# A change to a kernel

A Trainium2 kernel in Tile for eight cores. Each change is traced through the code before it is run; then its result is given, and at the end why.

## The inputs

From the reference program:

~~~python
kernel_name = 'mk_xattn_ffn_d1_seqx_r8_1ece05'
~~~

The reference program's inputs, by name, type and shape, before any split over the cores:

~~~text
x: bfloat16 [16, 256, 128]
ctx_768: bfloat16 [16, 64, 96]
L0_xattn_Wq: bfloat16 [128, 128]
L0_xattn_bq: bfloat16 [128]
L0_xattn_Wk: bfloat16 [96, 128]
L0_xattn_bk: bfloat16 [128]
L0_xattn_Wv: bfloat16 [96, 128]
L0_xattn_bv: bfloat16 [128]
L0_xattn_Wo: bfloat16 [128, 128]
L0_xattn_bo: bfloat16 [128]
L0_ffn_gate_w: bfloat16 [64, 128]
L0_ffn_gate_bias: bfloat16 [64]
L0_ffn_eg_w: bfloat16 [64, 64, 128]
L0_ffn_eu_w: bfloat16 [64, 64, 128]
L0_ffn_ed_w: bfloat16 [64, 128, 64]
L0_ffn_sg_w: bfloat16 [128, 128]
L0_ffn_su_w: bfloat16 [128, 128]
L0_ffn_sd_w: bfloat16 [128, 128]
~~~

## The kernel

This version passes the check below.

~~~python
import contextlib
import ml_dtypes
import numpy as np
import concourse.bass as bass
from concourse import mybir
from concourse.libnrt import PhysicalAddress, get_dma_mask_from_physical, logical_to_physical_core_id
BF = mybir.dt.bfloat16
F32 = mybir.dt.float32
I32 = mybir.dt.int32
ACT = mybir.ActivationFunctionType
ALU = mybir.AluOpType
AX = mybir.AxisListType
ENG = mybir.EngineType
RG = [list(range(8))]
SHARD = ("core_a", "core_b", "hbm")
SCALE = 1.0 / float(np.sqrt(8.0))
NFIX = 8
NLATE = 32 - NFIX
POOL = (0, 1, 2, 3, 4)
CACT = (5, 6, 7)
NEX = 6
LIMIT = 60.0
SAFE = "the value is a sum of one-hot products with a table of valid offsets"
def input_shard_spec():
    return {
        "x": (SHARD, None, None),
        "ctx_768": (SHARD, None, None),
        "L0_ffn_eg_w": (SHARD, None, None),
        "L0_ffn_eu_w": (SHARD, None, None),
        "L0_ffn_ed_w": (SHARD, None, None),
    }
C_SEL, C_ONE, C_M4, C_IO, C_TL, C_TU, C_EC, C_H, C_END = 0, 256, 320, 324, 388, 452, 516, 518, 534
def _consts():
    c = np.zeros((128, C_END), np.float32)
    for r in range(4):
        for hh in range(4):
            pp, s2 = divmod(hh, 2)
            o = C_SEL + pp * 128 + s2 * 64
            c[32 * r + hh, o : o + 64] = -1.0
    for p in range(128):
        s2 = p // 64
        for pp in range(2):
            o = C_ONE + pp * 32 + pp * 16 + s2 * 8
            c[p, o : o + 8] = 1.0
        c[p, C_M4 + (p % 32) // 8] = 1.0
        c[p, C_H + p // 8] = 1.0
    c[:, C_IO : C_IO + 64] = np.arange(64)[None]
    e = np.arange(64)
    c[:64, C_TL : C_TL + 64] = e[None, :] < e[:, None]
    c[:64, C_TU : C_TU + 64] = e[:, None] < e[None, :]
    c[:64, C_EC] = 128 * e
    c[:, C_EC + 1] = 1.0
    return c.astype(ml_dtypes.bfloat16)
def bc(ap, dim, n):
    shape = list(ap.shape)
    shape[dim] = n
    return ap.broadcast_to(shape)
def kernel(tc, ins, outs):
    nc = tc.nc
    out = outs[0]
    const_d = nc.inline_tensor(_consts(), name="kconst")
    ident_d = nc.inline_tensor(np.eye(128).astype(ml_dtypes.bfloat16), name="kident")
    x, ctx = ins["x"], ins["ctx_768"]
    with tc.sbuf_pool(name="sb", bufs=1) as sb:
        nc.scalar.preload_act_table_set("natural_log_exp_and_others")
        xs = sb.tile([128, 2, 2, 128], BF, name="xs")
        gu_raw = sb.tile([128, 8, 128], BF, name="gu_raw")
        d_raw = sb.tile([128, 8, 64], BF, name="d_raw")
        ctx_s = sb.tile([128, 96], BF, name="ctx_s")
        cst = sb.tile([128, C_END], BF, name="cst")
        idt = sb.tile([128, 128], BF, name="idt")
        bqf = sb.tile([128, 1], F32, name="bqf")
        wq = sb.tile([128, 128], BF, name="wq")
        wk = sb.tile([96, 128], BF, name="wk")
        wv = sb.tile([96, 128], BF, name="wv")
        wo = sb.tile([128, 128], BF, name="wo")
        bqk = sb.tile([128, 2], BF, name="bqk")
        rows = sb.tile([1, 2, 128], BF, name="rows")
        sh_raw = sb.tile([128, 3, 128], BF, name="sh_raw")
        gw_raw = sb.tile([64, 128], BF, name="gw_raw")
        gb = sb.tile([128, 64], BF, name="gb")
        gbc = sb.tile([64, 1], BF, name="gbc")
        sp = nc.sync.dma_start
        sp(out=xs[:].rearrange("p b j h -> p b (j h)"), in_=x.rearrange("b (p j) h -> p b (j h)", j=2))
        sp(out=idt[:], in_=ident_d[:, :])
        sp(out=ctx_s[:], in_=ctx.rearrange("b s c -> (b s) c"))
        sp(out=wk[:], in_=ins["L0_xattn_Wk"][:, :])
        sp(out=wq[:], in_=ins["L0_xattn_Wq"][:, :])
        sp(out=gu_raw[0:64], in_=ins["L0_ffn_eg_w"].rearrange("e i h -> i e h"))
        sp(out=gu_raw[64:128], in_=ins["L0_ffn_eu_w"].rearrange("e i h -> i e h"))
        sp(out=wv[:], in_=ins["L0_xattn_Wv"][:, :])
        sp(out=d_raw[:], in_=ins["L0_ffn_ed_w"].rearrange("e h i -> h e i"))
        sp(out=wo[:], in_=ins["L0_xattn_Wo"][:, :])
        sp(out=rows[:, 1], in_=ins["L0_xattn_bo"].rearrange("(o p) -> o p", o=1))
        sp(out=gw_raw[:], in_=ins["L0_ffn_gate_w"][:, :])
        for i, n in enumerate(("sg", "su", "sd")):
            sp(out=sh_raw[:, i], in_=ins[f"L0_ffn_{n}_w"][:, :])
        po = nc.gpsimd.dma_start
        po(out=cst[:], in_=const_d[:, :])
        po(out=bqk[:, 1:2], in_=ins["L0_xattn_bk"].rearrange("(p o) -> p o", o=1))
        po(out=bqk[:, 0:1], in_=ins["L0_xattn_bq"].rearrange("(p o) -> p o", o=1))
        po(out=rows[:, 0], in_=ins["L0_xattn_bv"].rearrange("(o p) -> o p", o=1))
        po(out=gb[:], in_=bc(ins["L0_ffn_gate_bias"].rearrange("(o e) -> o e", o=1), 0, 128))
        po(out=gbc[:], in_=ins["L0_ffn_gate_bias"].rearrange("(p o) -> p o", o=1))
        ident = idt[:]
        eps = sb.tile([128, 1], F32, name="eps")
        nc.vector.memset(eps[:], 1e-5)
        zer = sb.tile([128, 512], BF, name="zer")
        nc.vector.memset(zer[:], 0.0)
        ones1 = sb.tile([1, 128], BF, name="ones1")
        nc.vector.memset(ones1[:], 1.0)
        vbd = sb.tile([128, 2, 8, 32], BF, name="vbd")
        nc.vector.memset(vbd[:], 0.0)
        combT = sb.tile([128, 512], BF, name="combT")
        nc.vector.memset(combT[64:128], 0.0)
        ex = sb.tile([128, NFIX, 2, 64], BF, name="ex")
        nc.vector.memset(ex[64:128], 0.0)
        exl = sb.tile([128, NEX, 2, 64], BF, name="exl")
        nc.vector.memset(exl[64:128], 0.0)
        prm2 = sb.tile([128, 48], BF, name="prm2")
        nc.vector.memset(prm2[64:128], 0.0)
        biasp = sb.tile([128, 64], F32, name="biasp")
        my_gu = sb.tile([128, 1024], BF, name="my_gu")
        my_d = sb.tile([128, 1024], BF, name="my_d")
        all_gu = sb.tile([128, 8, 1024], BF, name="all_gu")
        all_d = sb.tile([128, 8, 1024], BF, name="all_d")
        w_gu = sb.tile([128, NFIX, 2, 2, 64], BF, name="w_gu")
        w_gul = sb.tile([128, NLATE, 2, 2, 64], BF, name="w_gul")
        w_d = [sb.tile([128, 128], BF, name=f"w_d{j}") for j in range(NFIX)]
        w_dl = sb.tile([128, NLATE, 128], BF, name="w_dl")
        shT = sb.tile([128, 448], BF, name="shT")
        x2h = sb.tile([128, 512], BF, name="x2h")
        res = sb.tile([128, 512], BF, name="res")
        got = [sb.tile([128, 512], BF, name=f"got{r}") for r in range(1, 8)]
        cnt_i = sb.tile([1, 2], I32, name="cnt_i")
        late_i = sb.tile([1, 48], I32, name="late_i")
        rank = sb.tile([64, 1], F32, name="rank")
        agu = all_gu[:].rearrange("p r f -> p (r f)")
        ad = all_d[:].rearrange("p r f -> p (r f)")
        def gather_gu(w, off, j, s2):
            return nc.gpsimd.tensor_copy(w[:, j, :, s2], agu[:, bass.ds(off, 128)].rearrange("p (g i) -> p g i", g=2))
        def gather_d(w, off, j, s2):
            ps = slice(64 * s2, 64 * s2 + 64)
            return nc.gpsimd.tensor_copy((w[j][ps] if isinstance(w, list) else w[ps, j]), ad[ps, bass.ds(off, 128)])
        def fetch_d(w, off, j, s2):
            ps = slice(64 * s2, 64 * s2 + 64)
            return nc.sync.dma_start(out=(w[j][ps] if isinstance(w, list) else w[ps, j]), in_=ad[ps, bass.ds(off, 128)])
        with tc.psum_pool(name="px", bufs=1) as px, tc.sbuf_pool(name="sm", bufs=1) as sm, tc.manual_schedule(engines={ENG.PE, ENG.Activation, ENG.DVE, ENG.SP, ENG.Pool}):
            def ring(shape, dt, name):
                return px.tile(shape, dt, name=name, tag="s", bufs=4)
            def one(tag, shape, dt, name):
                return px.tile(shape, dt, name=name, tag=tag, bufs=1)
            V, A, T = nc.vector, nc.scalar, nc.tensor
            x2 = px.tile([128, 4, 128], F32, name="x2")
            x2f = x2[:].rearrange("p t h -> p (t h)")
            def half(b):
                return slice(256 * b, 256 * b + 256)
            def ln_tiles(n, name):
                return [sb.tile([128, n] + sfx, F32, name=k + name) for k, sfx in (("st", [6]), ("mv", [2]), ("rs", []))]
            def rstd(rs, mv):
                A.activation(rs[:], mv[:, :, 1], ACT.Ln, bias=eps[:])
                A.activation(rs[:], rs[:], ACT.Exp, scale=-0.5)
            def warm(tag, n, cols=512):
                junk = ring([128, 512], F32, "junk") if tag == "s" else one(tag, [128, 512], F32, "junk")
                for _ in range(n):
                    T.matmul(junk[:, 0:cols], zer[:, 0:128], zer[:, 0:cols], start=True, stop=True)
            xn = sb.tile([128, 4, 128], BF, name="xn")
            xT = sb.tile([128, 512], BF, name="xT")
            qT = sb.tile([128, 512], BF, name="qT")
            kT = sb.tile([128, 2, 64], BF, name="kT")
            cT = sb.tile([96, 2, 2, 64], BF, name="cT")
            kbd = sb.tile([128, 2, 4, 64], BF, name="kbd")
            ln1 = [ln_tiles(2, f"a{b}") for b in range(2)]
            xT_ps = [None, None]
            q_ps = [None, None]
            def stats(b):
                st, mv, _ = ln1[b]
                for j in range(2):
                    V.bn_stats(st[:, j], xs[:, b, j])
                for j in range(2):
                    V.bn_aggr(mv[:, j], st[:, j])
            def norm(b, j):
                _, mv, rs = ln1[b]
                V.tensor_scalar(xn[:, 2 * b + j], xs[:, b, j], mv[:, j, 0:1], rs[:, j : j + 1], ALU.subtract, ALU.mult)
            def x_T(b):
                xT_ps[b] = ring([128, 256], BF, "xT_ps")
                for j in range(2):
                    T.transpose(xT_ps[b][:, 128 * j : 128 * j + 128], xn[:, 2 * b + j], ident)
            def q_mm(b):
                q_ps[b] = ring([128, 256], F32, "q_ps")
                T.matmul(q_ps[b][:], wq[:], xT[:, half(b)], start=True, stop=True)
            def k_bd(b):
                (G if b else V).tensor_tensor(kbd[:, b], bc(kT[:, b].unsqueeze(1), 1, 4), bc(cst[:, C_M4 : C_M4 + 4].unsqueeze(2), 2, 64), ALU.mult)
            G = nc.gpsimd
            gbf = sb.tile([64, 1], F32, name="gbf")
            r_gt = sb.tile([64, 64], F32, name="r_gt")
            r_eq = sb.tile([64, 64], F32, name="r_eq")
            prm = sb.tile([64, 64], BF, name="prm")
            ix_i = sb.tile([1, 64], I32, name="ix_i")
            rk = sb.tile([64, 1], F32, name="rk")
            stack = contextlib.ExitStack()
            G.tensor_copy(bqf[:], bqk[:, 0:1])
            cc = stack.enter_context(tc.collective(replica_groups=RG, shared_outs=[all_gu[:], all_d[:]], sems=2))
            qk_m = sb.tile([128, 3], F32, name="qk_m")
            qk_b = sb.tile([128, 1], BF, name="qk_b")
            bnd = sb.tile([1, 1], F32, name="bnd")
            bnd_i = sb.tile([1, 1], I32, name="bnd_i")
            def amax(i, ap):
                V.tensor_reduce(qk_m[:, i : i + 1], ap, AX.X, ALU.max, apply_absolute_value=True)
            warm("moe", 6)
            stats(0)
            cT_ps = one("r", [96, 128], BF, "cT_ps")
            T.transpose(cT_ps[:], ctx_s[:], ident)
            rstd(*ln1[0][:0:-1])
            A.copy(cT[:], bc(cT_ps[:].rearrange("c (b s) -> c b s", b=2).unsqueeze(2), 2, 2))
            stats(1)
            rstd(*ln1[1][:0:-1])
            T.matmul(x2f, ident, xs[:].rearrange("p b j h -> p (b j h)"), start=True, stop=True, skip_group_check=True)
            k_ps = one("c", [128, 2, 64], F32, "k_ps")
            T.matmul(k_ps[:], wk[:], cT[:, :, 0], start=True, stop=True)
            A.activation(kT[:], k_ps[:], ACT.Identity, bias=bqk[:, 1:2])
            norm(0, 0)
            norm(0, 1)
            x_T(0)
            warm("moe", 1)
            norm(1, 0)
            V.tensor_copy(xT[:, half(0)], xT_ps[0][:])
            norm(1, 1)
            q_mm(0)
            x_T(1)
            A.activation(qT[:, half(0)], q_ps[0][:], ACT.Identity, bias=bqk[:, 0:1])
            k_bd(0)
            k_bd(1)
            G.tensor_copy(gbf[:], gbc[:])
            G.tensor_scalar(r_gt[:], gb[0:64], gbf[:], None, ALU.is_gt)
            G.tensor_scalar(r_eq[:], gb[0:64], gbf[:], None, ALU.is_equal)
            amax(2, kT[:].rearrange("p b s -> p (b s)"))
            V.tensor_copy(xT[:, half(1)], xT_ps[1][:])
            tp = one("moe", [128, 8, 128], BF, "tp")
            for e in range(8):
                T.transpose(tp[:, e], gu_raw[:, e], ident)
            q_mm(1)
            amax(0, qT[:, half(0)])
            V.tensor_scalar(qT[:, half(1)], q_ps[1][:], bqf[:], None, ALU.add)
            V.tensor_copy(my_gu[:], tp[:].rearrange("p e f -> p (e f)"))
            amax(1, qT[:, half(1)])
            V.scalar_tensor_tensor(qk_b[:], qk_m[:, 0:1], qk_m[:, 1:2], qk_m[:, 2:3], ALU.max, ALU.mult)
            pT = sb.tile([128, 2, 4, 2, 256], BF, name="pT")
            def scores_T(b, r, m=None):
                rr = slice(32 * r, 32 * r + 32)
                e_ps = ring([128, 2, 256], F32, "e_ps")
                for pp in range(2):
                    T.matmul(e_ps[:, pp], kbd[rr, b, 2 * pp : 2 * pp + 2].rearrange("p h k -> p (h k)"), qT[rr, half(b)], start=True, stop=m is None, tile_position=(32 * r, 0))
                    if m is not None:
                        T.matmul(e_ps[:, pp], cst[rr, C_SEL + 128 * pp : C_SEL + 128 * pp + 128], m[rr, half(b)], start=False, stop=True, tile_position=(32 * r, 0))
                A.activation(pT[:, b, r], e_ps[:], ACT.Exp, scale=SCALE)
            for r in range(3):
                scores_T(0, r)
            warm("r", 2)
            scores_T(0, 3)
            scores_T(1, 0)
            v_ps = one("c", [128, 2, 128], F32, "v_ps")
            for b in range(2):
                T.matmul(v_ps[:, b], cT[:, b].rearrange("c u s -> c (u s)"), wv[:], start=True, stop=False)
                T.matmul(v_ps[:, b], ones1[:], rows[:, 0], start=False, stop=True)
            cc.remote_dma_broadcast_einops(all_gu[:], my_gu[:], remote_sem=cc.sems[0], repeat="R p f -> S p R f")
            G.tensor_tensor(r_eq[:], r_eq[:], cst[0:64, C_TL : C_TL + 64], ALU.mult)
            G.tensor_tensor(r_eq[:], r_eq[:], r_gt[:], ALU.add)
            G.tensor_scalar(biasp[:], gb[:], 0.5, None, ALU.add)
            scores_T(1, 1)
            bd_ps = one("r", [1, 16], F32, "bd_ps")
            T.matmul(bd_ps[:, 0:16], qk_b[:], cst[:, C_H : C_H + 16], start=True, stop=True)
            def v_bd(b):
                vv = v_ps[:, b].rearrange("k (r q d) -> k r q d", r=4, q=4)
                vb = vbd[:, b].rearrange("k p c -> k (p c)").rearrange("k (r z) -> k r z", r=4)
                for s2 in range(2):
                    ps = slice(64 * s2, 64 * s2 + 64)
                    for pp in range(2):
                        o = pp * 48 + s2 * 8
                        V.tensor_copy(vb[ps, :, o : o + 8], vv[ps, :, 2 * pp + s2])
            scores_T(1, 2)
            scores_T(1, 3)
            tp2 = one("moe", [128, 8, 128], BF, "tp2")
            for e in range(8):
                for s2 in range(2):
                    T.transpose(tp2[64 * s2 : 64 * s2 + 64, e], d_raw[:, e], ident)
            v_bd(0)
            V.tensor_reduce(bnd[:], bd_ps[:, 0:16], AX.X, ALU.max)
            V.tensor_scalar(bnd_i[:], bnd[:], LIMIT / SCALE, None, ALU.is_gt)
            v_bd(1)
            sT_ps = one("r", [128, 448], BF, "sT_ps")
            for i in range(3):
                T.transpose(sT_ps[:, 128 * i : 128 * i + 128], sh_raw[:, i], ident)
            T.transpose(sT_ps[:, 384:448], gw_raw[:], idt[0:64, 0:64])
            _, (big,) = nc.values_load_multi_w_load_instructions(bnd_i[0:1, 0:1], min_val=0, max_val=1, skip_runtime_bounds_check_because=SAFE)
            with tc.If(big > 0):
                m_sb = sb.tile([128, 4, 4, 32], BF, name="m_sb")
                mT = sb.tile([128, 512], BF, name="mT")
                V.memset(m_sb[:], 0.0)
                for b in range(2):
                    for r in range(4):
                        rr = slice(32 * r, 32 * r + 32)
                        s_ps = ring([128, 2, 256], F32, "s_ps")
                        for j in range(2):
                            t = 2 * b + j
                            T.matmul(s_ps[:, j], qT[rr, 128 * t : 128 * t + 128], kbd[rr, b].rearrange("p h k -> p (h k)"), start=True, stop=True, tile_position=(32 * r, 0))
                        V.tensor_reduce(m_sb[:, 2 * b : 2 * b + 2, r, 0:4], s_ps[:].rearrange("p j (h k) -> p j h k", h=4), AX.X, ALU.max)
                    mT_ps = ring([128, 256], BF, "mT_ps")
                    for j in range(2):
                        T.transpose(mT_ps[:, 128 * j : 128 * j + 128], m_sb[:, 2 * b + j].rearrange("p r c -> p (r c)"), ident)
                    A.copy(mT[:, half(b)], mT_ps[:])
                    for r in range(4):
                        scores_T(b, r, mT)
            at = sb.tile([128, 512], BF, name="at")
            rd = sb.tile([128, 512], F32, name="rd")
            xn2 = sb.tile([128, 4, 128], BF, name="xn2")
            ln2 = [ln_tiles(2, f"b{b}") for b in range(2)]
            hold = {}
            def attend_mm(b):
                den_ps = ring([128, 256], F32, "den_ps")
                for pp in range(2):
                    for r in range(4):
                        T.matmul(den_ps[32 * r : 32 * r + 32], cst[:, C_ONE + 32 * pp : C_ONE + 32 * pp + 32], pT[:, b, r, pp], start=(pp == 0), stop=(pp == 1), tile_position=(0, 32 * r))
                return den_ps
            def attend_v(b):
                od_ps = one("c" if b == 0 else "moe", [128, 256], F32, "od_ps")
                for pp in range(2):
                    for r in range(4):
                        T.matmul(od_ps[32 * r : 32 * r + 32], vbd[:, b, 2 * r + pp], pT[:, b, r, pp], start=(pp == 0), stop=(pp == 1), tile_position=(0, 32 * r))
                return od_ps
            def attend_ln(b, den_ps):
                A.activation(rd[:, half(b)], den_ps[:], ACT.Ln)
            def attend_rd(b):
                A.activation(rd[:, half(b)], rd[:, half(b)], ACT.Exp, scale=-1.0)
            def attend(b, od_ps):
                V.tensor_tensor(at[:, half(b)], od_ps[:], rd[:, half(b)], ALU.mult)
            def x2_add(b):
                for t in (2 * b, 2 * b + 1):
                    T.matmul(x2[:, t], at[:, 128 * t : 128 * t + 128], wo[:], start=False, stop=True, skip_group_check=True)
            def ln2_stats(b):
                st, mv, rs = ln2[b]
                for j in range(2):
                    V.bn_stats(st[:, j], x2[:, 2 * b + j])
                for j in range(2):
                    V.bn_aggr(mv[:, j], st[:, j])
                rstd(rs, mv)
            def xn2_op(b, j):
                _, mv, rs = ln2[b]
                V.tensor_scalar(xn2[:, 2 * b + j], x2[:, 2 * b + j], mv[:, j, 0:1], rs[:, j : j + 1], ALU.subtract, ALU.mult)
            with stack:
                V.tensor_reduce(rank[:], r_eq[:], AX.X, ALU.add)
                V.tensor_scalar(prm[:], cst[0:64, C_IO : C_IO + 64], rank[:], None, ALU.is_equal)
                V.tensor_copy(my_d[:], tp2[:].rearrange("p e f -> p (e f)"))
                V.tensor_scalar(rk[:], rank[:], float(2 * NFIX), None, ALU.is_ge)
                A.copy(shT[:], sT_ps[:])
                den = [attend_mm(b) for b in range(2)]
                od = [attend_v(0)]
                od.append(attend_v(1))
                ix_ps = one("r", [1, 64], F32, "ix_ps")
                T.matmul(ix_ps[:], cst[0:64, C_EC : C_EC + 1], prm[:], start=True, stop=True)
                for b in range(2):
                    attend_ln(b, den[b])
                for b in range(2):
                    attend_rd(b)
                attend(0, od[0])
                for t in range(4):
                    T.matmul(x2[:, t], ones1[:], rows[:, 1], start=False, stop=True, skip_group_check=True)
                warm("s", 1)
                x2_add(0)
                attend(1, od[1])
                V.tensor_copy(ix_i[:], ix_ps[:])
                x2_add(1)
                ln2_stats(0)
                ln2_stats(1)
                xn2_op(0, 0)
                xn2_op(0, 1)
                xn2_op(1, 0)
                A.preload_act_table_set("silu_and_others")
                warm("c", 4)
                cc.remote_dma_broadcast_einops(all_d[:], my_d[:], remote_sem=cc.sems[1], repeat="R p f -> S p R f")
                nc.gpsimd.tensor_copy(ex[0:64], bc(prm[:, 0 : 2 * NFIX].rearrange("p (j s) -> p j s", s=2).unsqueeze(3), 3, 64))
                cc.wait_inc(cc.sems[0], 16, acquire=[all_gu[:]])
                cc.wait_inc(cc.sems[1], 16, acquire=[all_d[:]])
            th = sb.tile([128, 4, 64], F32, name="th")
            sc = sb.tile([128, 4, 64], F32, name="sc")
            gm = sb.tile([128, 4, 8], F32, name="gm")
            g8 = sb.tile([128, 4, 8], F32, name="g8")
            gk = sb.tile([128, 4, 8], F32, name="gk")
            ms = sb.tile([128, 4, 64], F32, name="ms")
            t8 = sb.tile([128, 4, 8], F32, name="t8")
            ssum = sb.tile([128, 4], F32, name="ssum")
            rsum = sb.tile([128, 4], F32, name="rsum")
            sel = sb.tile([128, 4, 64], F32, name="sel")
            comb = sb.tile([128, 4, 64], BF, name="comb")
            x2T = [None, None]
            def bt(b):
                return slice(2 * b, 2 * b + 2)
            def to_h(b):
                x2T[b] = ring([128, 256], BF, "x2T_ps")
                for j in range(2):
                    T.transpose(x2T[b][:, 128 * j : 128 * j + 128], xn2[:, 2 * b + j], ident)
            def logits(b):
                V.tensor_copy(x2h[:, half(b)], x2T[b][:])
                lg = one("c" if b == 0 else "moe", [128, 2, 64], F32, "lg")
                for j in range(2):
                    t = 2 * b + j
                    T.matmul(lg[:, j], x2h[:, 128 * t : 128 * t + 128], shT[:, 384:448], start=True, stop=True)
                A.activation(th[:, bt(b)], lg[:], ACT.Tanh, scale=0.5)
            def r_sc(b):
                V.scalar_tensor_tensor(sc[:, bt(b)], th[:, bt(b)], 0.5, bc(biasp[:].unsqueeze(1), 1, 2), ALU.mult, ALU.add)
            def r_gm(b):
                V.tensor_reduce(gm[:, bt(b)], sc[:, bt(b)].rearrange("p t (g e) -> p t g e", g=8), AX.X, ALU.max)
            def r_g8(b):
                for t in (2 * b, 2 * b + 1):
                    V.max(g8[:, t], gm[:, t])
            def r_gk(b):
                V.tensor_tensor(gk[:, bt(b)], gm[:, bt(b)], bc(g8[:, bt(b), 3:4], 2, 8), ALU.is_ge)
            def r_ms(b):
                V.tensor_tensor(ms[:, bt(b)].rearrange("p t (g e) -> p (t g) e", g=8), sc[:, bt(b)].rearrange("p t (g e) -> p (t g) e", g=8), bc(gk[:, bt(b)].rearrange("p t g -> p (t g)").unsqueeze(2), 2, 8), ALU.mult)
            def r_t8(b):
                for t in (2 * b, 2 * b + 1):
                    V.max(t8[:, t], ms[:, t])
            def r_sum(b):
                V.tensor_reduce(ssum[:, bt(b)], t8[:, bt(b), 0:6], AX.X, ALU.add)
            def r_sel(b):
                for t in (2 * b, 2 * b + 1):
                    V.scalar_tensor_tensor(sel[:, t], ms[:, t], t8[:, t, 5:6], ms[:, t], ALU.is_ge, ALU.mult)
            def r_eps(b):
                V.tensor_scalar(ssum[:, bt(b)], ssum[:, bt(b)], 1e-8, None, ALU.add)
            def r_rec(b):
                V.reciprocal(rsum[:, bt(b)], ssum[:, bt(b)])
            def r_comb(b):
                for t in (2 * b, 2 * b + 1):
                    V.tensor_scalar(comb[:, t], sel[:, t], rsum[:, t : t + 1], None, ALU.mult)
            def r_combT(b):
                cbT_ps = one("moe" if b else "r", [64, 256], BF, "cbT_ps")
                for j in range(2):
                    T.transpose(cbT_ps[:, 128 * j : 128 * j + 128], comb[:, 2 * b + j], ident)
                V.tensor_copy(combT[0:64, half(b)], cbT_ps[:])
            s_sb = [sm.tile([128, 512], BF, name=f"s_sb{i}") for i in range(NFIX + 2)]
            u_sb = [sm.tile([128, 512], BF, name=f"u_sb{i}") for i in range(NFIX + 1)]
            su_sb = [sm.tile([128, 512], BF, name=f"su_sb{i}") for i in range(NFIX)]
            c_sb = [sm.tile([128, 512], BF, name=f"c_sb{i}") for i in range(3)]
            cu_sb = [sm.tile([128, 512], BF, name=f"cu_sb{i}") for i in range(4)]
            h_sb = [sm.tile([128, 512], BF, name=f"h_sb{i}") for i in range(5)]
            h_sh = sm.tile([128, 512], BF, name="h_sh")
            g_t, u_t, c_t = {}, {}, {}
            def wgu(w, j, g):
                return w[:, j, g].rearrange("p s i -> p (s i)")
            def s_of(j):
                return s_sb[NFIX if j < 0 else j][:]
            def gu_mm(j, t, g):
                t[j] = ring([128, 512], F32, "gu_ps")
                T.matmul(t[j][:], shT[:, 128 * g : 128 * g + 128] if j < 0 else wgu(w_gu, j, g), x2h[:], start=True, stop=True)
            def g_mm(j):
                gu_mm(j, g_t, 0)
            def u_mm(j):
                gu_mm(j, u_t, 1)
            def silu(j):
                A.activation(s_of(j), g_t[j][:], ACT.Silu)
            def pre(j):
                g_mm(j)
                u_mm(j)
                evac(j)
            def evac(j):
                silu(j)
                A.copy(u_sb[j if j >= 0 else NFIX][:], u_t[j][:])
                if j in POOL:
                    nc.gpsimd.tensor_tensor(su_sb[j][:], u_sb[j][:], s_of(j), ALU.mult)
            def cmb(j):
                c_t[j] = ring([128, 512], F32, "c_ps") if j in CACT else one(("c", "moe", "c", "moe", "r")[j], [128, 512], F32, "c_ps")
                T.matmul(c_t[j][:], ex[:, j].rearrange("p s f -> p (s f)"), combT[:], start=True, stop=True)
                if j in CACT:
                    A.copy(c_sb[(j + 1) % 3][:], c_t[j][:])
            def hid(j):
                V.tensor_tensor(h_sb[j % 5][:], (c_sb[(j + 1) % 3] if j in CACT else c_t[j])[:], su_sb[j][:], ALU.mult)
            def gate(j):
                V.tensor_tensor(su_sb[j][:], u_sb[j][:], s_of(j), ALU.mult)
            def down(j):
                for t in range(4):
                    h = (h_sh if j < 0 else h_sb[j % 5])[:, 128 * t : 128 * t + 128]
                    T.matmul(x2[:, t], h, shT[:, 256:384] if j < 0 else w_d[j][:], start=False, stop=True, skip_group_check=True)
            _, offs_po = nc.values_load_multi_w_load_instructions(ix_i[0:1, 0 : 2 * NFIX], engines=[ENG.Pool], min_val=0, max_val=63 * 128, skip_runtime_bounds_check_because=SAFE)
            for s in range(2 * NFIX):
                gather_gu(w_gu, offs_po[s], s // 2, s % 2)
            _, offs_sp = nc.values_load_multi_w_load_instructions(ix_i[0:1, 0 : 2 * NFIX], engines=[ENG.SP], min_val=0, max_val=63 * 128, skip_runtime_bounds_check_because=SAFE)
            for j in range(NFIX):
                fetch_d(w_d, offs_sp[2 * j], j, 0)
            for j in range(6, NFIX):
                fetch_d(w_d, offs_sp[2 * j + 1], j, 1)
            to_h(0)
            xn2_op(1, 1)
            to_h(1)
            logits(0)
            logits(1)
            r_sc(0)
            r_gm(0)
            pre(-1)
            r_g8(0)
            r_sc(1)
            r_gk(0)
            r_gm(1)
            r_ms(0)
            r_g8(1)
            pre(0)
            r_t8(0)
            r_gk(1)
            r_sum(0)
            r_ms(1)
            r_sel(0)
            r_eps(0)
            r_t8(1)
            r_rec(0)
            pre(1)
            for j in range(3):
                gather_d(w_d, offs_po[2 * j + 1], j, 1)
            pre(2)
            r_sum(1)
            r_comb(0)
            r_sel(1)
            r_eps(1)
            r_rec(1)
            pre(3)
            r_combT(0)
            r_comb(1)
            pre(4)
            for j in range(3, 6):
                gather_d(w_d, offs_po[2 * j + 1], j, 1)
            r_combT(1)
            lt = one("r", [64, 64], F32, "lt")
            act_f = sb.tile([64, 1], F32, name="act_f")
            act_b = sb.tile([64, 1], BF, name="act_b")
            pos = sb.tile([64, 1], F32, name="pos")
            for t in range(4):
                T.matmul(lt[:, 0:1], comb[:, t], cst[:, C_EC + 1 : C_EC + 2], start=(t == 0), stop=(t == 3))
            g_mm(5)
            cmb(0)
            cmb(1)
            u_mm(5)
            evac(5)
            V.scalar_tensor_tensor(act_f[:], lt[:, 0:1], 0.0, rk[:], ALU.is_gt, ALU.mult)
            V.tensor_copy(act_b[:], act_f[:])
            V.tensor_tensor(h_sh[:], u_sb[NFIX][:], s_of(-1), ALU.mult)
            lp = one("r", [64, 64], F32, "lp")
            T.matmul(lp[:, 0:1], cst[0:64, C_TU : C_TU + 64], act_b[:], start=True, stop=True)
            hid(0)
            pre(6)
            cmb(2)
            hid(1)
            V.tensor_copy(pos[:], lp[:, 0:1])
            V.tensor_scalar(prm2[0:64], cst[0:64, C_IO : C_IO + 48], pos[:], act_f[:], ALU.is_equal, ALU.mult)
            pre(7)
            cmb(3)
            hid(2)
            li = one("r", [1, 64], F32, "li")
            T.matmul(li[:, 0:48], cst[0:64, C_EC : C_EC + 1], prm2[0:64], start=True, stop=True)
            T.matmul(li[:, 48:49], act_b[:], cst[0:64, C_EC + 1 : C_EC + 2], start=True, stop=True)
            cmb(5)
            gate(5)
            V.tensor_scalar(cnt_i[:, 0:1], li[:, 48:49], 1.0, None, ALU.max)
            V.tensor_copy(late_i[:], li[:, 0:48])
            down(-1)
            cmb(6)
            cmb(4)
            A.copy(exl[0:64], bc(prm2[0:64, 0 : 2 * NEX].rearrange("p (j s) -> p j s", s=2).unsqueeze(3), 3, 64))
            down(0)
            cmb(7)
            for j in range(3, NFIX):
                if j + 1 == NFIX:
                    _, (n,) = nc.values_load_multi_w_load_instructions(cnt_i[0:1, 0:1], min_val=1, max_val=48, skip_runtime_bounds_check_because=SAFE)
                if j < NFIX - 2:
                    down(j - 2)
                hid(j)
                if j < 5:
                    gate(j + 3)
            gp, up, cp = [None] * 2, [None] * 2, [None] * 2
            for i in range(2):
                gp[i], up[i] = ring([128, 512], F32, "g_l"), ring([128, 512], F32, "u_l")
                cp[i] = one("moe" if i else "c", [128, 512], F32, "c_l")
            sl = s_sb[NFIX:] + s_sb[:2]
            s_w, s_wd, s_pe, s_pc, s_a, s_cu, s_h, s_x2, s_done, s_hp = (tc.alloc_semaphore(n) for n in ("s_w", "s_wd", "s_pe", "s_pc", "s_a", "s_cu", "s_h", "s_x2", "s_done", "s_hp"))
            s_d = [tc.alloc_semaphore(f"s_d{i}") for i in range(8)]
            fin = [t[:] for t in (w_dl, w_gul, *w_d[4:], x2h, combT, all_gu, all_d, prm2, exl, x2, res, *h_sb, late_i, *gp, *up, *cp, *sl, *c_sb[:2], *cu_sb)]
            with tc.tile_critical(name="late", done={(s_done, 1): fin}):
                regs = {}
                def late_down(k, ts=range(4), sem=None, count=None):
                    nc.tensor.wait_ge(s_wd, k + 1)
                    nc.tensor.wait_ge(s_d[k % 8], 16 * (k // 8 + 1))
                    nc.tensor.wait_ge(sem or s_h, count or k + 1)
                    for t in ts:
                        m = nc.tensor.matmul(x2[:, t], h_sb[(NFIX + k) % 5][:, 128 * t : 128 * t + 128], w_dl[:, k], start=False, stop=True, skip_group_check=True)
                    return m
                def item_down(k):
                    late_down(k) if k >= 0 else down(NFIX + k)
                def late_h(k, parts=1, eng=nc.vector, sem=s_h):
                    eng.wait_ge(s_a, 2 * k + 2)
                    for i in range(parts):
                        eng.wait_ge(s_cu, k + 1 + (i if eng is nc.vector else 0))
                        cols = slice(512 // parts * i, 512 // parts * (i + 1))
                        eng.tensor_tensor(h_sb[(NFIX + k) % 5][:, cols], sl[k % 4][:, cols], cu_sb[k % 4][:, cols], ALU.mult).then_inc(sem, 1)
                def late_c(k):
                    c = cp[k % 2]
                    if k >= 2:
                        nc.tensor.wait_ge(s_a, 2 * k - 3)
                    if k < NEX:
                        m = nc.tensor.matmul(c[:], exl[:, k].rearrange("p s f -> p (s f)"), combT[:], start=True, stop=True)
                    else:
                        for s2 in range(2):
                            m = nc.tensor.matmul(c[64 * s2 : 64 * s2 + 64], bc(prm2[:, 2 * k + s2 : 2 * k + s2 + 1], 1, 64), combT[:], start=True, stop=True, tile_position=(0, 64 * s2))
                    m.then_inc(s_pc, 1)
                def late_pair(k):
                    b = k % 2
                    if k % 8 == 0:
                        for eng in (ENG.Pool, ENG.SP):
                            _, v = nc.values_load_multi_w_load_instructions(late_i[0:1, 2 * k : 2 * k + 16], engines=[eng], min_val=0, max_val=63 * 128, skip_runtime_bounds_check_because=SAFE)
                            regs.update({(eng, 2 * k + i): v[i] for i in range(16)})
                    if k % 2 == 0:
                        for i in (k, k + 1):
                            gather_gu(w_gul, regs[ENG.Pool, 2 * i], i, 0)
                            gather_gu(w_gul, regs[ENG.Pool, 2 * i + 1], i, 1).then_inc(s_w, 1)
                        nc.gpsimd.wait_ge(s_w, k + 2)
                        for i in (k, k + 1):
                            gather_d(w_dl, regs[ENG.Pool, 2 * i + 1], i, 1).then_inc(s_wd, 1)
                        nc.gpsimd.wait_ge(s_wd, k + 2)
                    if k >= 8:
                        nc.sync.wait_ge(s_pe, 2 * (k - 4) + 1)
                    fetch_d(w_dl, regs[ENG.SP, 2 * k], k, 0).then_inc(s_d[k % 8], 16)
                    if k == 0:
                        late_c(0)
                    nc.tensor.wait_ge(s_w, k + 1)
                    if k >= 2:
                        nc.tensor.wait_ge(s_a, 2 * k - 2)
                    nc.tensor.matmul(gp[b][:], wgu(w_gul, k, 0), x2h[:], start=True, stop=True).then_inc(s_pe, 1)
                    if k >= 2:
                        nc.tensor.wait_ge(s_cu, k - 1)
                    nc.tensor.matmul(up[b][:], wgu(w_gul, k, 1), x2h[:], start=True, stop=True).then_inc(s_pe, 1)
                    if k + 1 < NLATE:
                        late_c(k + 1)
                    item_down(k - 4)
                    nc.scalar.wait_ge(s_pc, k + 1)
                    if k >= 2:
                        nc.scalar.wait_ge(s_cu, k - 1)
                    nc.scalar.copy(c_sb[b][:], cp[b][:]).then_inc(s_a, 1)
                    nc.scalar.wait_ge(s_pe, 2 * k + 1)
                    if k >= 4:
                        nc.scalar.wait_ge(s_h, k - 3)
                    nc.scalar.activation(sl[k % 4][:], gp[b][:], ACT.Silu).then_inc(s_a, 1)
                def late_cu(k, parts=1):
                    nc.vector.wait_ge(s_a, 2 * k + 1)
                    nc.vector.wait_ge(s_pe, 2 * k + 2)
                    if k >= 4:
                        nc.vector.wait_ge(s_h, k - 3)
                    for i in range(parts):
                        cols = slice(512 // parts * i, 512 // parts * (i + 1))
                        nc.vector.tensor_tensor(cu_sb[k % 4][:, cols], up[k % 2][:, cols], c_sb[k % 2][:, cols], ALU.mult).then_inc(s_cu, 1)
                def last_down(k):
                    late_cu(k, 2)
                    if k:
                        late_h(k - 1, 2, eng=nc.gpsimd, sem=s_hp)
                    late_h(k, 2)
                    for i in (3, 2):
                        item_down(k - i)
                    if not k:
                        item_down(-1)
                    for i in range(2):
                        if k:
                            late_down(k - 1, (2 * i, 2 * i + 1), s_hp, i + 1)
                        m = late_down(k, (2 * i, 2 * i + 1), count=max(k, 1) + i)
                    m.then_inc(s_x2, 1)
                    nc.vector.wait_ge(s_x2, 1)
                    nc.vector.tensor_copy(res[:], x2f).then_inc(s_done, 1)
                def late(k):
                    late_pair(k)
                    if k + 1 == NLATE:
                        return last_down(k)
                    with nc.If(n <= 2 * (k + 1)):
                        last_down(k)
                    with nc.Else():
                        late_cu(k)
                        if k:
                            late_h(k - 1)
                        late(k + 1)
                    for eng in (nc.gpsimd, nc.tensor, nc.scalar, nc.vector, nc.sync):
                        eng.nop(nofuse=True)
                late(0)
            with tc.collective(replica_groups=RG, shared_outs=[t[:] for t in got], sems=7) as cc:
                for arm in tc.SwitchCoreId([ENG.Pool, ENG.SP, ENG.Activation]):
                    rank0 = arm.logical - arm.logical % 8
                    r = arm.logical - rank0
                    def mask(a, b):
                        return get_dma_mask_from_physical(*(logical_to_physical_core_id(rank0 + k, arm.node_id_4) for k in (a, b)))
                    if r:
                        pa = PhysicalAddress.from_phys(logical_to_physical_core_id(rank0, arm.node_id_4), node_id=arm.node_id_4)
                        cc.remote_dma(got[r - 1][:], res[:], remote_sem=cc.sems[r - 1], pid=pa.pnc, routing_id=pa.rid, dma_engine_mask=mask(r, 0))
                    else:
                        cc.wait_entry_barrier(synchronizes=[got[0][:]])
                        for k, eng in zip((0, 1, 4, 5, 2, 3, 6, 7), (nc.sync, nc.sync, nc.scalar, nc.scalar, nc.sync, nc.scalar, nc.sync, nc.scalar)):
                            if k:
                                cc.wait_inc(cc.sems[k - 1], mask(k, 0).bit_count(), acquire=[got[k - 1][:]])
                            eng.dma_start(
                                out=out[2 * k : 2 * k + 2].rearrange("b (p j) h -> p b (j h)", j=2),
                                in_=(got[k - 1] if k else res)[:].rearrange("p (b f) -> p b f", b=2))
~~~

## The check

Each version is built for the chip and then run in the instruction-level simulator with its race detector on. The run must end, and the outputs must be finite and agree with the reference within bounds. A version can fail by a data race, a semaphore race, a deadlock, NaN or inf, wrong values, a read of memory that it has not written, or a refusal by the build. The simulator fills memory that was never written with NaN and refuses most reads of bytes that still belong to an earlier tile. Tile gives a tile its slot at its first write; tiles of one tag take their slots in the order in which the code first writes them, while other ready work may be reordered; a deadlock over slots is found when the kernel is built. The race detector takes semaphore waits and drains, with what follows from them, as order. Queue order serves between TensorE's matmuls and transposes, except in the row-tile case below; on another engine it does not order a compute instruction's write after an earlier compute instruction's read, whatever the distance. It also counts as data races, when nothing orders them, two engines on one PSUM bank and 32-partition quadrant, reads included; two matmuls from different row tiles of one tiling mode into one bank and quadrant; and two Pool instructions in which different Q7 cores both read or both write the same 16 partitions, the cores being counted from each operand's start partition. A wait on an engine's compute instruction covers its earlier compute instructions. Most reads of SBUF or PSUM bytes last written under another tensor's name are refused, padding included.

## Change 1, to the kernel above

~~~diff
--- before.py
+++ after.py
@@ -151,8 +151,9 @@
             def one(tag, shape, dt, name):
                 return px.tile(shape, dt, name=name, tag=tag, bufs=1)
             V, A, T = nc.vector, nc.scalar, nc.tensor
-            x2 = px.tile([128, 4, 128], F32, name="x2")
-            x2f = x2[:].rearrange("p t h -> p (t h)")
+            x2s = [px.tile([128, 512], F32, name=f"x2_{i}") for i in range(2)]
+            def x2(t):
+                return x2s[t // 2][:, t % 2 * 128 : t % 2 * 128 + 128]
             def half(b):
                 return slice(256 * b, 256 * b + 256)
             def ln_tiles(n, name):
@@ -209,13 +210,16 @@
                 V.tensor_reduce(qk_m[:, i : i + 1], ap, AX.X, ALU.max, apply_absolute_value=True)
             warm("moe", 6)
             stats(0)
-            cT_ps = one("r", [96, 128], BF, "cT_ps")
+            cT_ps = one("moe", [96, 128], BF, "cT_ps")
             T.transpose(cT_ps[:], ctx_s[:], ident)
             rstd(*ln1[0][:0:-1])
             A.copy(cT[:], bc(cT_ps[:].rearrange("c (b s) -> c b s", b=2).unsqueeze(2), 2, 2))
             stats(1)
             rstd(*ln1[1][:0:-1])
-            T.matmul(x2f, ident, xs[:].rearrange("p b j h -> p (b j h)"), start=True, stop=True, skip_group_check=True)
+            def x2_init(i):
+                T.matmul(x2s[i][:, 256:512], zer[:, 0:128], zer[:, 0:256], start=True, stop=True, skip_group_check=True)
+                T.matmul(x2s[i][:, 0:256], ident, xs[:].rearrange("p b j h -> p (b j h)")[:, half(i)], start=True, stop=True, skip_group_check=True)
+            x2_init(1)
             k_ps = one("c", [128, 2, 64], F32, "k_ps")
             T.matmul(k_ps[:], wk[:], cT[:, :, 0], start=True, stop=True)
             A.activation(kT[:], k_ps[:], ACT.Identity, bias=bqk[:, 1:2])
@@ -256,7 +260,7 @@
                 A.activation(pT[:, b, r], e_ps[:], ACT.Exp, scale=SCALE)
             for r in range(3):
                 scores_T(0, r)
-            warm("r", 2)
+            warm("moe", 2)
             scores_T(0, 3)
             scores_T(1, 0)
             v_ps = one("c", [128, 2, 128], F32, "v_ps")
@@ -268,8 +272,8 @@
             G.tensor_tensor(r_eq[:], r_eq[:], r_gt[:], ALU.add)
             G.tensor_scalar(biasp[:], gb[:], 0.5, None, ALU.add)
             scores_T(1, 1)
-            bd_ps = one("r", [1, 16], F32, "bd_ps")
-            T.matmul(bd_ps[:, 0:16], qk_b[:], cst[:, C_H : C_H + 16], start=True, stop=True)
+            bd_ps = x2s[1][0:1, 480:496]
+            T.matmul(bd_ps, qk_b[:], cst[:, C_H : C_H + 16], start=False, stop=True, skip_group_check=True)
             def v_bd(b):
                 vv = v_ps[:, b].rearrange("k (r q d) -> k r q d", r=4, q=4)
                 vb = vbd[:, b].rearrange("k p c -> k (p c)").rearrange("k (r z) -> k r z", r=4)
@@ -285,13 +289,14 @@
                 for s2 in range(2):
                     T.transpose(tp2[64 * s2 : 64 * s2 + 64, e], d_raw[:, e], ident)
             v_bd(0)
-            V.tensor_reduce(bnd[:], bd_ps[:, 0:16], AX.X, ALU.max)
+            V.tensor_reduce(bnd[:], bd_ps, AX.X, ALU.max)
             V.tensor_scalar(bnd_i[:], bnd[:], LIMIT / SCALE, None, ALU.is_gt)
             v_bd(1)
-            sT_ps = one("r", [128, 448], BF, "sT_ps")
+            sT_ps = x2s[0][:, 256:480].bitcast(BF)
             for i in range(3):
                 T.transpose(sT_ps[:, 128 * i : 128 * i + 128], sh_raw[:, i], ident)
             T.transpose(sT_ps[:, 384:448], gw_raw[:], idt[0:64, 0:64])
+            T.matmul(x2s[0][:, 0:256], ident, xs[:].rearrange("p b j h -> p (b j h)")[:, half(0)], start=True, stop=True, skip_group_check=True)
             _, (big,) = nc.values_load_multi_w_load_instructions(bnd_i[0:1, 0:1], min_val=0, max_val=1, skip_runtime_bounds_check_because=SAFE)
             with tc.If(big > 0):
                 m_sb = sb.tile([128, 4, 4, 32], BF, name="m_sb")
@@ -336,39 +341,39 @@
                 V.tensor_tensor(at[:, half(b)], od_ps[:], rd[:, half(b)], ALU.mult)
             def x2_add(b):
                 for t in (2 * b, 2 * b + 1):
-                    T.matmul(x2[:, t], at[:, 128 * t : 128 * t + 128], wo[:], start=False, stop=True, skip_group_check=True)
+                    T.matmul(x2(t), at[:, 128 * t : 128 * t + 128], wo[:], start=False, stop=True, skip_group_check=True)
             def ln2_stats(b):
                 st, mv, rs = ln2[b]
                 for j in range(2):
-                    V.bn_stats(st[:, j], x2[:, 2 * b + j])
+                    V.bn_stats(st[:, j], x2(2 * b + j))
                 for j in range(2):
                     V.bn_aggr(mv[:, j], st[:, j])
                 rstd(rs, mv)
             def xn2_op(b, j):
                 _, mv, rs = ln2[b]
-                V.tensor_scalar(xn2[:, 2 * b + j], x2[:, 2 * b + j], mv[:, j, 0:1], rs[:, j : j + 1], ALU.subtract, ALU.mult)
+                V.tensor_scalar(xn2[:, 2 * b + j], x2(2 * b + j), mv[:, j, 0:1], rs[:, j : j + 1], ALU.subtract, ALU.mult)
             with stack:
                 V.tensor_reduce(rank[:], r_eq[:], AX.X, ALU.add)
                 V.tensor_scalar(prm[:], cst[0:64, C_IO : C_IO + 64], rank[:], None, ALU.is_equal)
                 V.tensor_copy(my_d[:], tp2[:].rearrange("p e f -> p (e f)"))
                 V.tensor_scalar(rk[:], rank[:], float(2 * NFIX), None, ALU.is_ge)
-                A.copy(shT[:], sT_ps[:])
+                A.copy(shT[:], sT_ps)
                 den = [attend_mm(b) for b in range(2)]
                 od = [attend_v(0)]
                 od.append(attend_v(1))
-                ix_ps = one("r", [1, 64], F32, "ix_ps")
-                T.matmul(ix_ps[:], cst[0:64, C_EC : C_EC + 1], prm[:], start=True, stop=True)
+                ix_ps = x2s[1][0:1, 256:320]
+                T.matmul(ix_ps, cst[0:64, C_EC : C_EC + 1], prm[:], start=False, stop=True, skip_group_check=True)
                 for b in range(2):
                     attend_ln(b, den[b])
                 for b in range(2):
                     attend_rd(b)
                 attend(0, od[0])
                 for t in range(4):
-                    T.matmul(x2[:, t], ones1[:], rows[:, 1], start=False, stop=True, skip_group_check=True)
+                    T.matmul(x2(t), ones1[:], rows[:, 1], start=False, stop=True, skip_group_check=True)
                 warm("s", 1)
                 x2_add(0)
                 attend(1, od[1])
-                V.tensor_copy(ix_i[:], ix_ps[:])
+                V.tensor_copy(ix_i[:], ix_ps)
                 x2_add(1)
                 ln2_stats(0)
                 ln2_stats(1)
@@ -433,7 +438,7 @@
                 for t in (2 * b, 2 * b + 1):
                     V.tensor_scalar(comb[:, t], sel[:, t], rsum[:, t : t + 1], None, ALU.mult)
             def r_combT(b):
-                cbT_ps = one("moe" if b else "r", [64, 256], BF, "cbT_ps")
+                cbT_ps = one("moe" if b else "c", [64, 256], BF, "cbT_ps")
                 for j in range(2):
                     T.transpose(cbT_ps[:, 128 * j : 128 * j + 128], comb[:, 2 * b + j], ident)
                 V.tensor_copy(combT[0:64, half(b)], cbT_ps[:])
@@ -468,7 +473,7 @@
                 if j in POOL:
                     nc.gpsimd.tensor_tensor(su_sb[j][:], u_sb[j][:], s_of(j), ALU.mult)
             def cmb(j):
-                c_t[j] = ring([128, 512], F32, "c_ps") if j in CACT else one(("c", "moe", "c", "moe", "r")[j], [128, 512], F32, "c_ps")
+                c_t[j] = ring([128, 512], F32, "c_ps") if j in CACT else one(("c", "moe", "c", "moe", "c")[j], [128, 512], F32, "c_ps")
                 T.matmul(c_t[j][:], ex[:, j].rearrange("p s f -> p (s f)"), combT[:], start=True, stop=True)
                 if j in CACT:
                     A.copy(c_sb[(j + 1) % 3][:], c_t[j][:])
@@ -479,7 +484,7 @@
             def down(j):
                 for t in range(4):
                     h = (h_sh if j < 0 else h_sb[j % 5])[:, 128 * t : 128 * t + 128]
-                    T.matmul(x2[:, t], h, shT[:, 256:384] if j < 0 else w_d[j][:], start=False, stop=True, skip_group_check=True)
+                    T.matmul(x2(t), h, shT[:, 256:384] if j < 0 else w_d[j][:], start=False, stop=True, skip_group_check=True)
             _, offs_po = nc.values_load_multi_w_load_instructions(ix_i[0:1, 0 : 2 * NFIX], engines=[ENG.Pool], min_val=0, max_val=63 * 128, skip_runtime_bounds_check_because=SAFE)
             for s in range(2 * NFIX):
                 gather_gu(w_gu, offs_po[s], s // 2, s % 2)
@@ -527,12 +532,12 @@
             for j in range(3, 6):
                 gather_d(w_d, offs_po[2 * j + 1], j, 1)
             r_combT(1)
-            lt = one("r", [64, 64], F32, "lt")
+            lt = x2s[1][0:64, 448:512]
             act_f = sb.tile([64, 1], F32, name="act_f")
             act_b = sb.tile([64, 1], BF, name="act_b")
             pos = sb.tile([64, 1], F32, name="pos")
             for t in range(4):
-                T.matmul(lt[:, 0:1], comb[:, t], cst[:, C_EC + 1 : C_EC + 2], start=(t == 0), stop=(t == 3))
+                T.matmul(lt[:, 0:1], comb[:, t], cst[:, C_EC + 1 : C_EC + 2], start=False, stop=(t == 3), skip_group_check=True)
             g_mm(5)
             cmb(0)
             cmb(1)
@@ -541,8 +546,8 @@
             V.scalar_tensor_tensor(act_f[:], lt[:, 0:1], 0.0, rk[:], ALU.is_gt, ALU.mult)
             V.tensor_copy(act_b[:], act_f[:])
             V.tensor_tensor(h_sh[:], u_sb[NFIX][:], s_of(-1), ALU.mult)
-            lp = one("r", [64, 64], F32, "lp")
-            T.matmul(lp[:, 0:1], cst[0:64, C_TU : C_TU + 64], act_b[:], start=True, stop=True)
+            lp = x2s[1][0:64, 384:448]
+            T.matmul(lp[:, 0:1], cst[0:64, C_TU : C_TU + 64], act_b[:], start=False, stop=True, skip_group_check=True)
             hid(0)
             pre(6)
             cmb(2)
@@ -552,9 +557,9 @@
             pre(7)
             cmb(3)
             hid(2)
-            li = one("r", [1, 64], F32, "li")
-            T.matmul(li[:, 0:48], cst[0:64, C_EC : C_EC + 1], prm2[0:64], start=True, stop=True)
-            T.matmul(li[:, 48:49], act_b[:], cst[0:64, C_EC + 1 : C_EC + 2], start=True, stop=True)
+            li = x2s[1][0:1, 320:384]
+            T.matmul(li[:, 0:48], cst[0:64, C_EC : C_EC + 1], prm2[0:64], start=False, stop=True, skip_group_check=True)
+            T.matmul(li[:, 48:49], act_b[:], cst[0:64, C_EC + 1 : C_EC + 2], start=False, stop=True, skip_group_check=True)
             cmb(5)
             gate(5)
             V.tensor_scalar(cnt_i[:, 0:1], li[:, 48:49], 1.0, None, ALU.max)
@@ -580,15 +585,15 @@
             sl = s_sb[NFIX:] + s_sb[:2]
             s_w, s_wd, s_pe, s_pc, s_a, s_cu, s_h, s_x2, s_done, s_hp = (tc.alloc_semaphore(n) for n in ("s_w", "s_wd", "s_pe", "s_pc", "s_a", "s_cu", "s_h", "s_x2", "s_done", "s_hp"))
             s_d = [tc.alloc_semaphore(f"s_d{i}") for i in range(8)]
-            fin = [t[:] for t in (w_dl, w_gul, *w_d[4:], x2h, combT, all_gu, all_d, prm2, exl, x2, res, *h_sb, late_i, *gp, *up, *cp, *sl, *c_sb[:2], *cu_sb)]
-            with tc.tile_critical(name="late", done={(s_done, 1): fin}):
+            fin = [t[:] for t in (w_dl, w_gul, *w_d[4:], x2h, combT, all_gu, all_d, prm2, exl, *x2s, res, *h_sb, late_i, *gp, *up, *cp, *sl, *c_sb[:2], *cu_sb)]
+            with tc.tile_critical(name="late", done={(s_done, 2): fin}):
                 regs = {}
                 def late_down(k, ts=range(4), sem=None, count=None):
                     nc.tensor.wait_ge(s_wd, k + 1)
                     nc.tensor.wait_ge(s_d[k % 8], 16 * (k // 8 + 1))
                     nc.tensor.wait_ge(sem or s_h, count or k + 1)
                     for t in ts:
-                        m = nc.tensor.matmul(x2[:, t], h_sb[(NFIX + k) % 5][:, 128 * t : 128 * t + 128], w_dl[:, k], start=False, stop=True, skip_group_check=True)
+                        m = nc.tensor.matmul(x2(t), h_sb[(NFIX + k) % 5][:, 128 * t : 128 * t + 128], w_dl[:, k], start=False, stop=True, skip_group_check=True)
                     return m
                 def item_down(k):
                     late_down(k) if k >= 0 else down(NFIX + k)
@@ -665,10 +670,11 @@
                     for i in range(2):
                         if k:
                             late_down(k - 1, (2 * i, 2 * i + 1), s_hp, i + 1)
-                        m = late_down(k, (2 * i, 2 * i + 1), count=max(k, 1) + i)
-                    m.then_inc(s_x2, 1)
+                        late_down(k, (2 * i, 2 * i + 1), count=max(k, 1) + i).then_inc(s_x2, 1)
                     nc.vector.wait_ge(s_x2, 1)
-                    nc.vector.tensor_copy(res[:], x2f).then_inc(s_done, 1)
+                    nc.vector.tensor_copy(res[:, half(0)], x2s[0][:, 0:256]).then_inc(s_done, 1)
+                    nc.scalar.wait_ge(s_x2, 2)
+                    nc.scalar.copy(res[:, half(1)], x2s[1][:, 0:256]).then_inc(s_done, 1)
                 def late(k):
                     late_pair(k)
                     if k + 1 == NLATE:
~~~

### Trace

1. Hunks in order.
   - `x2` splits into tiles `x2_0` and `x2_1`, each [128,512] F32. `x2(t)` picks tile t//2, columns t%2*128.
   - `cT_ps` moves from tag "r" to "moe". `x2_init(1)` writes zeros to columns 256:512, then xs to 0:256.
   - `warm("r", 2)` becomes "moe".
   - `bd_ps` becomes `x2s[1][0:1, 480:496]`, with start=False.
   - `sT_ps` becomes a BF view of `x2s[0][:, 256:480]`, followed by the xs matmul into `x2s[0][:, 0:256]`.
   - The residual, statistics and `down` accesses become `x2(t)`. `ix_ps` becomes `x2s[1][0:1, 256:320]`.
   - `cbT_ps` b=0 and `cmb(4)` move to "c".
   - `lt`, `lp` and `li` become `x2s[1]` columns 448, 384 and 320:369.
   - In the late block, s_x2 counts 2 and s_done counts 2. Scalar copies the second half of `res`.

2. PSUM space. Before: x2 1, "s" 4, "moe" 1, "r" 1, "c" 1, which is 8 banks. After: x2_0, x2_1, "s" 4, "moe", "c", again 8. A surviving "r" user would need a ninth. The old users were cT_ps, the two warms, bd, sT, ix, cbT(0), cmb(4), lt, lp and li, and each is rewritten in the diff. The total fits exactly.

3. Leftover names. `x2f` appeared in the initial matmul and in the final copy, both replaced. The old `x2[:, t]` sites were x2_add, ln2_stats, xn2_op, the bias loop, down and late_down, and all are now calls. The `fin` entry is `*x2s`. `ix_ps[:]` and `bd_ps[:, 0:16]` are adjusted, and lt, lp and li are sliced as APs. No name dangles.

4. Slots of "moe": could a tile be first written before its predecessor's last reader in program order? The sequence is junk(6), cT_ps, junk(1), tp, junk(2), tp2, od(1), lg(1), cbT(1), cmb1, cmb3, c_l.
   - cT_ps is read by `A.copy(cT[:], ...)` before `warm("moe", 1)`.
   - tp is read by the `my_gu` copy, which stands before the first `scores_T`, so `warm("moe", 2)` waits on V. V there waits at most on `q_mm(1)`, already ahead on the PE.
   - tp2 is read by `V.tensor_copy(my_d[:], ...)` before `attend_v(1)`.
   - cmb1 is read by hid(1) before cmb(3), and cmb3 by hid(3) before the late block.
   Every wait points backward, so no cycle arises.

5. Slots of "c": k_ps, v_ps, od(0), junk(4), lg(0), cbT(0), cmb0, cmb2, cmb4, c_l.
   - lg(0) is read by Tanh in `logits(0)`, long before `r_combT(0)`.
   - cbT(0) is copied out inside `r_combT(0)`, before `cmb(0)`.
   - hid(0) precedes cmb(2). hid(2) precedes the line `cmb(4)`.
   - hid(4) runs in the j loop, before the critical block writes cp[0].
   The new `cmb(4)` was the tight one, and `hid(2)` stands ahead of it.

6. Written bits in `x2s[1]`. The first matmul clears the bank and zeroes 256:512. The second, to 0:256 with start=True, clears the bank again and sets only 0:256. The Trainium skill's PSUM page says first_mm clears bits over the whole 2 KiB bank and leaves data. So 256:512 holds zeros with bits clear, and 0:256 holds xs with bits set. Later writes:
   - bd at 480:496 overwrites.
   - ix at 256:320 overwrites.
   - lt at 448: the t=0 matmul overwrites and sets the bit, t=1..3 add.
   - lp at 384 overwrites once.
   - li at 320:368 and at 368 overwrite once.
   The column ranges are disjoint, so per-quadrant bit setting hits no later writer. No later start=True or transpose targets this bank. Residual adds to 0:256 find set bits.

7. Written bits in `x2s[0]`. Only `x2_init(1)` is called; is bank 0 initialised? Four transposes write the BF view: 224 F32 columns give 448 BF columns, of which 0:384 and 384:448 are filled. Each run is even and starts on a word. The Trainium skill says such a transpose clears the bank's bits, so an earlier residual would have been lost. Here the xs matmul into 0:256 comes after them with start=True, restoring the bits. The transposed data stays readable for `A.copy(shT[:], sT_ps)`. Columns 480:512 are unwritten, but nobody reads them, since the final copy takes 0:256 only.

8. Numerics of the split. xs flattens as p,(b j h), so `half(i)` is b=i and t=2b+j. x2(3) is x2s[1] columns 128:256, matching j=1. The final copies put x2s[0] in res 0:256 and x2s[1] in 256:512, the former layout.

9. Bank sharing across engines. Scratch reads by V (bd, ix, lt, lp, li) now share a bank with PE accumulation. These are ordinary tile accesses outside the critical block; Tile orders same-bank pairs of one tensor. For example, `x2_add(1)` comes after `V.tensor_copy(ix_i[:], ix_ps)`, and `down(-1)` after the late_i copy. Do these waits cycle? Each follows program order, and the engine streams keep that order, so none does. Row tiles: lt uses K=128, lp and ix K=64 from row 0, the bias K=1 from row 0; none starts at another row tile. The row-tiled scores go to the "s" ring.

10. Late block, k=0. Before the tail loop, `item_down(-3)`, `item_down(-2)` and `item_down(-1)` run for all t. Then i=0: late_down(0,(0,1)) with s_h>=1, and its t=1 matmul raises s_x2 to 1. i=1: t=2,3 raises it to 2. V waits for 1 and reads x2s[0], while the PE may still write x2s[1], another bank. Scalar waits for 2 and reads x2s[1], after every write there. For k=10, s_h stands at 9 before the two halves, and the counts are 10 and 11. At i=0 late_down(9,(0,1)) precedes late_down(10,(0,1)). For k=23 the early return reaches the same code. Matmuls complete in program order, so each increment covers the earlier PE writes.

11. Scalar's stall. Could its wait for s_x2>=2 block something the PE needs? Its s_a increments for k are issued in `late_pair(k)`, ahead of `last_down`. No later scalar work feeds the tail.

12. `s_done`. Old: one increment, value 1. New: one from V, one from scalar, value 2. Only one arm of the nested If runs, so exactly two increments occur. Value 2 needs both, so neither can stand in for the other. The remote DMA and the output store for k=0 read `res`, which `fin` lists, after both halves.

13. Operand legality. Scalar and V read PSUM and write bf16 to SBUF. PE F32 outputs stay in one bank (256 columns maximum), and the transpose output dtype equals its input's. zer is memset before `x2_init(1)`, and qk_b is written before bd.

14. Weighing. No certain or possible fault was found. The riskiest access is scratch and shT staging inside the accumulator banks. It is closed by the start=True xs matmul after the transposes in bank 0, and by start=False on disjoint columns in bank 1. The builder's handling of the bitcast view is not printed. The forecast is that the version passes.

Verdict before the run: it passes the check (chance of passing: 83 in 100).

### Result

The version passed the check.

## Why change 1 passed

A near version deadlocked:

~~~text
concourse.bass_interp.DeadlockException: Deadlock detected!
Tile li_841 (needed by I-842, InstMatmult from kernel.py::558) is waiting for a slot of tag 'moe' of pool 'px' (bufs=1); all of that tag's slots are held by c_ps_838.
If the tiles on a line above must be live at the same time, raise bufs= for their tag or give some of them another tag.
Core 0, ins I-843, InstMatmult from kernel.py::559 deadlocked waiting for instruction I-842, InstMatmult from kernel.py::558 to start in instruction I-843
Core 0, ins I-845, InstMatmult from kernel.py::474 deadlocked waiting for instruction I-843, InstMatmult from kernel.py::559 to start in instruction I-845
[cut]
~~~

From that version to this one (the hunks that bear on the fault; 5 others are left out):

~~~diff
--- before.py
+++ after.py
@@ -217,6 +217,8 @@
             stats(1)
             rstd(*ln1[1][:0:-1])
-            for i in range(2):
+            def x2_init(i):
+                T.matmul(x2s[i][:, 256:512], zer[:, 0:128], zer[:, 0:256], start=True, stop=True, skip_group_check=True)
                 T.matmul(x2s[i][:, 0:256], ident, xs[:].rearrange("p b j h -> p (b j h)")[:, half(i)], start=True, stop=True, skip_group_check=True)
+            x2_init(1)
             k_ps = one("c", [128, 2, 64], F32, "k_ps")
             T.matmul(k_ps[:], wk[:], cT[:, :, 0], start=True, stop=True)
@@ -555,7 +558,7 @@
             cmb(3)
             hid(2)
-            li = one("moe", [1, 64], F32, "li")
-            T.matmul(li[:, 0:48], cst[0:64, C_EC : C_EC + 1], prm2[0:64], start=True, stop=True)
-            T.matmul(li[:, 48:49], act_b[:], cst[0:64, C_EC + 1 : C_EC + 2], start=True, stop=True)
+            li = x2s[1][0:1, 320:384]
+            T.matmul(li[:, 0:48], cst[0:64, C_EC : C_EC + 1], prm2[0:64], start=False, stop=True, skip_group_check=True)
+            T.matmul(li[:, 48:49], act_b[:], cst[0:64, C_EC + 1 : C_EC + 2], start=False, stop=True, skip_group_check=True)
             cmb(5)
             gate(5)
~~~

The fragile place is the small index result `li`, written between `cmb(3)` and its reader `hid(3)`. The line that keeps it right is `li = x2s[1][0:1, 320:384]`: it claims no slot.

In the near version it was `one("moe", [1, 64], F32, "li")`. `cmb(3)` had just filled the single "moe" slot, likely the message's c_ps_838. That tile is read by `hid(3)`, which on the Vector queue stands after `V.tensor_scalar(cnt_i[:, 0:1], li[:, 48:49], ...)`. So `li` needs `hid(3)` to free the slot, and `hid(3)` stands behind a read of `li`. The message shows I-842 waiting for that slot and later TensorE work (I-843, I-845) queued behind it.

Placing `li` in an accumulator bank is safe because `x2_init(1)` writes 256:512 first, and then the `start=True` matmul to 0:256 clears the bank's bits, as the Trainium skill's PSUM page says of `first_mm`. The `start=False` writes then overwrite columns 320:368 and 368, and the bits of the sums in 0:256 survive. The slot rule comes from the message; the order comes from the code.

On a chip. No chip run of this version is shown, and a pass in the simulator leaves that open.

The trace in hindsight. The forecast was right. Steps 4 and 5 decided the slot question: neither tag's list holds `li`, and each reader precedes the next writer. Step 6 closed the bits.

Step 2 is false in "the two warms": the only removed "r" warm is one call, `warm("r", 2)`, one tile with two matmuls; the total of 8 banks stands.

Step 13 is false in "write bf16 to SBUF" as a rule for all the new reads: `res` and `shT` are bf16, but `bnd`, `act_f` and `pos` are F32, and `ix_i`, `cnt_i` and `late_i` are I32. It is also false in "256 columns maximum": that holds for the outputs in `x2s`, but the moved `warm("moe", 2)` and `cmb(4)` write 512 F32 columns, which is exactly one bank. The operands stay legal.

Step 14 left the bitcast view open; the pass settles that the builder takes it.

To carry over. When a PSUM tile is moved to another one-slot tag, check that the slot's previous tile has its last reader ahead, on that reader's own queue, of any instruction that reads the moved tile. When scratch is instead put in an accumulator bank, check the bits that each start flag clears.
